# A change to a kernel

A Trainium2 kernel in Tile for eight cores. Each change is traced through the code before it is run; then its result is given, and at the end why.

## The inputs

From the reference program:

~~~python
kernel_name = 'mk_xattn_ffn_d1_seqx_r2_aa3513'
~~~

The reference program's inputs, by name, type and shape, before any split over the cores:

~~~text
x: bfloat16 [8, 512, 512]
ctx_1024: bfloat16 [8, 77, 512]
L0_xattn_Wq: bfloat16 [512, 512]
L0_xattn_bq: bfloat16 [512]
L0_xattn_Wk: bfloat16 [512, 512]
L0_xattn_bk: bfloat16 [512]
L0_xattn_Wv: bfloat16 [512, 512]
L0_xattn_bv: bfloat16 [512]
L0_xattn_Wo: bfloat16 [512, 512]
L0_xattn_bo: bfloat16 [512]
L0_ffn_ln1_weight: bfloat16 [512]
L0_ffn_ln1_bias: bfloat16 [512]
L0_ffn_ln2_weight: bfloat16 [512]
L0_ffn_ln2_bias: bfloat16 [512]
L0_ffn_qkv_weight: bfloat16 [768, 512]
L0_ffn_proj_weight: bfloat16 [512, 512]
L0_ffn_router_weight: bfloat16 [512, 8]
L0_ffn_moe_w1: bfloat16 [8, 512, 1024]
L0_ffn_moe_w2: bfloat16 [8, 1024, 512]
~~~

## The kernel

This version passes the check below. Parts that the changes do not touch are left out, as marked.

~~~python
import concourse.bass as bass
from concourse import mybir
from concourse.masks import make_identity
AF = mybir.ActivationFunctionType
OP = mybir.AluOpType
F32 = mybir.dt.float32
BF = mybir.dt.bfloat16
I32 = mybir.dt.int32
U32 = mybir.dt.uint32
ET = mybir.EngineType
AX = mybir.AxisListType
GROUP = [list(range(8))]
EPS = 1e-5
CAP = 1280.0
NEG = -1.0e30
SCALE = 1.0 / (32.0 ** 0.5)
HALF = 256
def input_shard_spec():
    return {}
def kernel(tc, ins, outs):
    nc = tc.nc
    out = outs[0]
    V, S, G, PE = nc.vector, nc.scalar, nc.gpsimd, nc.tensor
    x_rows = ins["x"].rearrange("s (q r) d -> (s q) r d", r=32)
    ctx_rows = ins["ctx_1024"].rearrange("s k d -> (s k) d")
# ... lines 26 to 39 stand in the diff
        V.memset(ones[:], 1.0)
        tri = cp.tile([128, 128], BF, name="tri")
        V.memset(tri[:], 1.0)
        G.affine_select(tri[:], tri[:], pattern=[[1, 128]], compare_op=OP.is_gt, fill=0.0, base=0, channel_multiplier=-1)
        iota256 = cp.tile([128, HALF], BF, name="iota256")
        G.iota(iota256[:], pattern=[[1, HALF]], base=0, channel_multiplier=0, allow_small_or_imprecise_dtypes=True)
        iotaf = cp.tile([128, HALF], F32, name="iotaf")
        G.iota(iotaf[:], pattern=[[1, HALF]], base=0, channel_multiplier=0, allow_small_or_imprecise_dtypes=True)
        iota8 = cp.tile([128, 8], F32, name="iota8")
        G.iota(iota8[:], pattern=[[1, 8]], base=0, channel_multiplier=0, allow_small_or_imprecise_dtypes=True)
        pi = cp.tile([128, 1], I32, name="pi")
        G.iota(pi[:], pattern=[[0, 1]], base=0, channel_multiplier=1)
        pil = cp.tile([128, 1], I32, name="pil")
        V.tensor_scalar(pil[:], pi[:], 15, None, op0=OP.bitwise_and)
        psi = cp.tile([128, 1], I32, name="psi")
        V.tensor_scalar(psi[:], pi[:], 4, None, op0=OP.arith_shift_right)
        pf = cp.tile([128, 3], F32, name="pf")
        V.tensor_copy(pf[:, 0:1], pil[:])
        V.tensor_copy(pf[:, 1:2], psi[:])
        V.tensor_copy(pf[:, 2:3], pi[:])
        cs = cp.tile([128, 8, 16], F32, name="cs")
        G.iota(cs[:], pattern=[[1, 8], [0, 16]], base=0, channel_multiplier=0, allow_small_or_imprecise_dtypes=True)
        cil = cp.tile([128, 8, 16], F32, name="cil")
        G.iota(cil[:], pattern=[[0, 8], [1, 16]], base=0, channel_multiplier=0, allow_small_or_imprecise_dtypes=True)
        V.tensor_scalar(cs[:], cs[:], pf[:, 1:2], None, op0=OP.is_ge)
        V.tensor_scalar(cil[:], cil[:], pf[:, 0:1], None, op0=OP.is_equal)
        V.tensor_tensor(cs[:], cs[:], cil[:], op=OP.mult)
        maskB = cp.tile([128, 128], BF, name="maskB")
        V.tensor_scalar(maskB[:], cs[:].rearrange("p a b -> p (a b)"), 1.0, -NEG, op0=OP.subtract, op1=OP.mult)
# ... lines 69 to 131 stand in the diff
            bq, bk = vecs[:, 0:4], vecs[:, 4:8]
            l1w, l1b, l2w, l2b = vecs[:, 8:12], vecs[:, 12:16], vecs[:, 16:20], vecs[:, 20:24]
            KW = 4 * 77
            kvm = a1.tile([128, KW + 528], BF, name="kvm")
            G.memset(kvm[:, KW:], 0.0)
            vm = kvm[:, KW:].rearrange("p (h d) -> p h d", h=16)
            G.memset(vm[0:77, :, 32:33], 1.0)
            ctxT = a1.tile([128, 4, 77], BF, name="ctxT")
            b = bank(BF, 1024)
            for k in range(4):
                PE.transpose(b[:, k * 128 : k * 128 + 77], ctx[:, k * 128 : k * 128 + 128], ident[0:77, 0:77])
            V.tensor_copy(ctxT[:], b[:, 0:512].rearrange("p (k c) -> p k c", k=4)[:, :, 0:77])
# ... lines 144 to 157 stand in the diff
            kva = a1.tile([128, 8, KW + 528], BF, name="kva")
# ... lines 159 to 194 stand in the diff
                for q in range(2):
                    a3 = av[q][:, 0:264].rearrange("p (h d) -> p h d", h=8)
                    rr = rall[:, grp, 8 * q : 8 * q + 8]
                    V.reciprocal(rr, a3[:, :, 32])
                    V.tensor_tensor(
# ... lines 200 to 209 stand in the diff
                            c = (u * 4 + m) * 64
                            PE.matmul(
# ... lines 212 to 225 stand in the diff
                        PE.matmul(
                            av[h // 8][64 * u : 64 * u + 64, (h % 8) * 33 : (h % 8) * 33 + 33],
                            pts[h % 4][:, c : c + 64],
# ... lines 229 to 286 stand in the diff
                        qkT[32 * g : 32 * g + 32, 0:4, t * 128 : t * 128 + 128], start=False, stop=True,
                    )
# ... lines 289 to 328 stand in the diff
        for t in range(4):
            V.max(m8[:, t, :], lg[:, t, :])
            V.max_index(ix[:, t, :], m8[:, t, :], lg[:, t, :])
        ixf = kp.tile([128, 4, 2], F32, name="ixf")
        V.tensor_copy(ixf[:], ix[:, :, 0:2])
        oh = [kp.tile([128, 4, 8], F32, name=f"oh{i}") for i in range(2)]
        for i in range(2):
            V.tensor_tensor(oh[i][:], iota8[:].unsqueeze(1).to_broadcast([128, 4, 8]), ixf[:, :, i : i + 1].to_broadcast([128, 4, 8]), op=OP.is_equal)
        M = kp.tile([128, 4, 8], F32, name="M")
        V.tensor_tensor(M[:], oh[0][:], oh[1][:], op=OP.add)
        Ms = kp.tile([128, 3, 8], BF, name="Ms")
        V.tensor_tensor(Ms[:, 0:2, :], M[:, bass.ds(0, 2, step=2), :], M[:, bass.ds(1, 2, step=2), :], op=OP.add)
        V.tensor_tensor(Ms[:, 2, :], Ms[:, 0, :], Ms[:, 1, :], op=OP.add)
        b = bank()
        PE.matmul(b[:, 0:16], tri[:], Ms[:, 0:2, :].rearrange("p a e -> p (a e)"), start=True, stop=True)
        PE.matmul(b[:, 16:32], ones[:], Ms[:, 0:2, :].rearrange("p a e -> p (a e)"), start=True, stop=True)
        cf = kp.tile([1, 3, 16], F32, name="cf")
        ci = kp.tile([1, 16, 3], I32, name="ci")
        V.tensor_scalar(cf[:, 0, :], b[0:1, 16:32], 1.0, None, op0=OP.max)
        V.tensor_scalar(cf[:, 1, :], b[0:1, 16:32], 128.0, 127.0, op0=OP.is_gt, op1=OP.mult)
        V.tensor_scalar(cf[:, 2, :], b[0:1, 16:32], 128.0, 511.0, op0=OP.is_gt, op1=OP.mult)
        V.tensor_scalar(cf[:, 1:3, :], cf[:, 1:3, :], 1.0, None, op0=OP.add)
        V.tensor_copy(ci[:], cf[:].rearrange("p a b -> p b a"))
        R = kp.tile([128, 4, 8], F32, name="R")
        R4 = R[:].rearrange("p (a u) e -> p a u e", u=2)
        M4 = M[:].rearrange("p (a u) e -> p a u e", u=2)
        rk = b[:, 0:16].rearrange("p (a e) -> p a e", a=2)
        V.tensor_scalar(R4[:, :, 0, :], rk, 1.0, None, op0=OP.add)
        V.tensor_tensor(R4[:, :, 1, :], R4[:, :, 0, :], M4[:, :, 0, :], op=OP.add)
        V.tensor_tensor(R[:], R[:], M[:], op=OP.mult)
        V.tensor_scalar(R[:], R[:], -1.0, None, op0=OP.add)
        allc = kp.tile([128, 8, 8], BF, name="allc")
        with tc.collective(replica_groups=GROUP, shared_outs=[allc[:]], sems=1) as cc:
            (recv,) = cc.sems
            inc = cc.remote_dma_broadcast_einops(allc[:], Ms[:, 2, :], remote_sem=recv, repeat="R p e -> S p R e")
            cc.wait_inc(recv, inc, acquire=[allc[:]])
# ... lines 365 to 367 left out
        S.activation(ee[:], dd[:], AF.Exp)
        p1 = kp.tile([128, 4, 1], F32, name="p1")
        V.tensor_scalar(p1[:], ee[:], 1.0, None, op0=OP.add)
        V.reciprocal(p1[:], p1[:])
        p2 = kp.tile([128, 4, 1], F32, name="p2")
        V.tensor_tensor(p2[:], p1[:], ee[:], op=OP.mult)
        pe_ = kp.tile([128, 4, 8], F32, name="pe_")
        V.tensor_tensor(oh[0][:], oh[0][:], p1[:].to_broadcast([128, 4, 8]), op=OP.mult)
        V.tensor_tensor(oh[1][:], oh[1][:], p2[:].to_broadcast([128, 4, 8]), op=OP.mult)
        V.tensor_tensor(pe_[:], oh[0][:], oh[1][:], op=OP.add)
        pre = kp.tile([128, 4, 8], F32, name="pre")
        V.memset(pre[:, 0, :], 0.0)
        for t in range(3):
            V.tensor_tensor(pre[:, t + 1, :], pre[:, t, :], M[:, t, :], op=OP.add)
        tot = kp.tile([128, 8], F32, name="tot")
        V.tensor_reduce(tot[:], allc[:].rearrange("p r e -> p e r"), axis=AX.X, op=OP.add)
        totb = kp.tile([128, 8], BF, name="totb")
        V.tensor_copy(totb[:], tot[:])
        lessc = kp.tile([128, 8, 8], F32, name="lessc")
        V.tensor_tensor(lessc[:], allc[:], less[:].unsqueeze(2).to_broadcast([128, 8, 8]), op=OP.mult)
        lsum = kp.tile([128, 8], F32, name="lsum")
        V.tensor_reduce(lsum[:], lessc[:].rearrange("p r e -> p e r"), axis=AX.X, op=OP.add)
        b = bank()
        PE.matmul(b[:, 0:8], tri[:], totb[:], start=True, stop=True)
        V.tensor_tensor(lsum[:], lsum[:], b[:, 0:8], op=OP.add)
        ok = kp.tile([128, 4, 8], F32, name="ok")
        V.tensor_tensor(ok[:], pre[:], lsum[:].unsqueeze(1).to_broadcast([128, 4, 8]), op=OP.add)
        V.tensor_scalar(ok[:], ok[:], CAP, None, op0=OP.is_lt)
        TW = kp.tile([128, 4, 8, 3], BF, name="TW")
        V.tensor_tensor(TW[:, :, :, 2], pe_[:], ok[:], op=OP.mult)
# ... lines 398 to 514 stand in the diff
~~~

## The check

Each version is built for the chip and then run in the instruction-level simulator with its race detector on. The run must end, and the outputs must be finite and agree with the reference within bounds. A version can fail by a data race, a semaphore race, a deadlock, NaN or inf, wrong values, a read of memory that it has not written, or a refusal by the build. The simulator fills memory that was never written with NaN and refuses most reads of bytes that still belong to an earlier tile. Tile gives a tile its slot at its first write; tiles of one tag take their slots in the order in which the code first writes them, while other ready work may be reordered; a deadlock over slots is found when the kernel is built.

## Change 1, to the kernel above

~~~diff
--- before.py
+++ after.py
@@ -26,14 +26,16 @@
     pid = nc.partition_id()
     with (
         tc.sbuf_pool(name="const", bufs=1) as cp,
-        tc.sbuf_pool(name="wts", bufs=4) as wp,
+        tc.sbuf_pool(name="wts", bufs=6) as wp,
         tc.sbuf_pool(name="keep", bufs=1) as kp,
         tc.psum_pool(name="ps", bufs=1) as pp,
     ):
         nbank = [0]
-        def bank(dtype=F32, n=512):
-            nbank[0] += 1
-            return pp.tile([128, n], dtype, name=f"b{nbank[0] % 8}")
+        def bank(dtype=F32, n=512, i=None):
+            if i is None:
+                nbank[0] = (nbank[0] + 1) % 8
+                i = nbank[0]
+            return pp.tile([128, n], dtype, name=f"b{i}")
         ident = cp.tile([128, 128], BF, name="ident")
         make_identity(nc, ident[:])
         ones = cp.tile([128, 128], BF, name="ones")
@@ -69,63 +71,50 @@
         mall = cp.tile([77, 8, 3, 4], BF, name="mall")
         V.memset(mall[:], 0.0)
         G.affine_select(mall[:], mall[:], pattern=[[4, 8], [32, 3], [1, 4]], compare_op=OP.is_ge, fill=NEG, base=0, channel_multiplier=-1)
-        maskX = cp.tile([77, 12], BF, name="maskX")
+        maskX = cp.tile([77, 64], BF, name="maskX")
+        V.memset(maskX[:], 0.0)
         pid_p = G.partition_id()
-        G.tensor_copy(maskX[:], mall[:, bass.ds(pid_p, 1), :, :].rearrange("p a b c -> p (a b c)"))
+        G.tensor_copy(maskX[:, 0:12], mall[:, bass.ds(pid_p, 1), :, :].rearrange("p a b c -> p (a b c)"))
         fall = cp.tile([128, 8, 8], F32, name="fall")
         V.memset(fall[:], 1.0)
         G.affine_select(fall[:], fall[:], pattern=[[1, 8], [-1, 8]], compare_op=OP.is_gt, fill=0.0, base=0, channel_multiplier=0)
         less = cp.tile([128, 8], F32, name="less")
         G.tensor_copy(less[:], fall[:, bass.ds(pid_p, 1), :].rearrange("p a b -> p (a b)"))
-        mhalf = cp.tile([128, 1], F32, name="mhalf")
+        mhalf = cp.tile([128, 4], F32, name="mhalf")
         V.memset(mhalf[:], -0.5)
         rows = kp.tile([24, 128], BF, name="rows")
         xt = kp.tile([128, 4, 512], BF, name="xt")
-        nc.sync.dma_start(xt[:], x_rows[:, bass.ds(pid * 4, 4), :])
-        for i, n in enumerate(["L0_xattn_bq", "L0_xattn_bk", "L0_ffn_ln1_weight", "L0_ffn_ln1_bias", "L0_ffn_ln2_weight", "L0_ffn_ln2_bias"]):
-            nc.scalar.dma_start(rows[4 * i : 4 * i + 4, :], ins[n].rearrange("(m p) -> m p", p=128))
         resid = kp.tile([128, 4, 512], F32, name="resid")
         z = kp.tile([128, 4, 512], BF, name="z")
         vecs = kp.tile([128, 24], F32, name="vecs")
         rw = kp.tile([128, 4, 8], BF, name="rw")
+        lg = kp.tile([128, 4, 8], F32, name="lg")
         with tc.sbuf_pool(name="A", bufs=1) as ap_:
-          a1_cm = tc.sbuf_pool(name="A1", bufs=1)
-          a1 = a1_cm.__enter__()
-          if True:
+            a1_cm = tc.sbuf_pool(name="A1", bufs=1)
+            a1 = a1_cm.__enter__()
             ctx = a1.tile([77, 512], BF, name="ctx")
-            nc.sync.dma_start(ctx[:], ins["ctx_1024"][bass.ds(pid, 1), :, :].rearrange("a k d -> (a k) d"))
-            wx = {}
-            for n in ["Wk", "Wv", "Wq", "Wo"]:
-                wx[n] = (ap_ if n == "Wo" else a1).tile([128, 4, 512], BF, name=n)
-                nc.sync.dma_start(wx[n][:], ins["L0_xattn_" + n].rearrange("(k p) d -> p k d", p=128))
+            wk = a1.tile([128, 4, 512], BF, name="wA")
+            wv = ap_.tile([128, 4, 512], BF, name="wB")
+            wq = a1.tile([128, 4, 512], BF, name="wq")
             bvb = ap_.tile([128, 512], BF, name="bvb")
+            bob = ap_.tile([128, 512], BF, name="bob")
+            qkvr = a1.tile([128, 6, 512], BF, name="qkvr")
+            def wview(n):
+                return ins[n].rearrange("(k p) d -> p k d", p=128)
+            qv = ins["L0_ffn_qkv_weight"].rearrange("(g c d) h -> g d c h", g=4, c=6, d=32)
+            for i, n in enumerate(["L0_xattn_bq", "L0_xattn_bk", "L0_ffn_ln1_weight", "L0_ffn_ln1_bias", "L0_ffn_ln2_weight", "L0_ffn_ln2_bias"]):
+                nc.scalar.dma_start(rows[4 * i : 4 * i + 4, :], ins[n].rearrange("(m p) -> m p", p=128))
             nc.scalar.dma_start(bvb[:], ins["L0_xattn_bv"][:].partition_broadcast(128))
-            bob = ap_.tile([128, 512], BF, name="bob")
             nc.scalar.dma_start(bob[:], ins["L0_xattn_bo"][:].partition_broadcast(128))
-            nc.scalar.dma_start(rw[:], ins["L0_ffn_router_weight"].rearrange("(k p) e -> p k e", p=128))
-            qkvr = a1.tile([128, 6, 512], BF, name="qkvr")
-            qv = ins["L0_ffn_qkv_weight"].rearrange("(g c d) h -> g d c h", g=4, c=6, d=32)
-            for g in range(4):
-                nc.sync.dma_start(qkvr[32 * g : 32 * g + 32, :, :], qv[g])
-            prr = a1.tile([128, 4, 512], BF, name="prr")
-            nc.sync.dma_start(prr[:], ins["L0_ffn_proj_weight"].rearrange("(k p) d -> p k d", p=128))
-            w1s, w2s = [], []
-            for e in range(8):
-                a = wp.tile([128, 4, 1024], BF, name="w1")
-                nc.sync.dma_start(a[:], ins["L0_ffn_moe_w1"][e].rearrange("(k p) f -> p k f", p=128))
-                b = wp.tile([128, 8, 512], BF, name="w2")
-                nc.sync.dma_start(b[:], ins["L0_ffn_moe_w2"][e].rearrange("(k p) f -> p k f", p=128))
-                w1s.append(a)
-                w2s.append(b)
-            def bnorm(src, tag):
-                st = ap_.tile([128, 6], F32, name="st" + tag)
-                V.bn_stats(st[:], src)
-                mv = ap_.tile([128, 2], F32, name="mv" + tag)
-                V.bn_aggr(mv[:], st[:])
-                r = ap_.tile([128, 1], F32, name="rs" + tag)
-                V.tensor_scalar(r[:], mv[:, 1:2], EPS, None, op0=OP.add)
-                G.tensor_tensor(r[:], r[:], mhalf[:], op=OP.pow)
-                return mv, r
+            nc.scalar.dma_start(rw[:], wview("L0_ffn_router_weight"))
+            with tc.manual_schedule(engines={ET.SP}):
+                nc.sync.dma_start(ctx[:], ins["ctx_1024"][bass.ds(pid, 1), :, :].rearrange("a k d -> (a k) d"))
+                nc.sync.dma_start(wk[:], wview("L0_xattn_Wk"))
+                nc.sync.dma_start(wv[:], wview("L0_xattn_Wv"))
+                nc.sync.dma_start(xt[:], x_rows[:, bass.ds(pid * 4, 4), :])
+                nc.sync.dma_start(wq[:], wview("L0_xattn_Wq"))
+                for g in range(4):
+                    nc.sync.dma_start(qkvr[32 * g : 32 * g + 32, :, :], qv[g])
             b = bank(BF, 1024)
             PE.transpose(b[:, 0:24], rows[:], ident[0:24, 0:24])
             V.tensor_copy(vecs[:], b[:, 0:24])
@@ -144,14 +133,14 @@
             b = bank()
             for m in range(4):
                 for k in range(4):
-                    PE.matmul(b[:, m * 77 : m * 77 + 77], wx["Wk"][:, k, m * 128 : m * 128 + 128], ctxT[:, k, :], start=(k == 0), stop=(k == 3))
+                    PE.matmul(b[:, m * 77 : m * 77 + 77], wk[:, k, m * 128 : m * 128 + 128], ctxT[:, k, :], start=(k == 0), stop=(k == 3))
             V.tensor_tensor(
                 kvm[:, 0:KW].rearrange("p (m c) -> p m c", m=4), b[:, 0:KW].rearrange("p (m c) -> p m c", m=4),
                 bk.unsqueeze(2).to_broadcast([128, 4, 77]), op=OP.add,
             )
             b = bank()
             for k in range(4):
-                PE.matmul(b[0:77, :], ctxT[:, k, :], wx["Wv"][:, k, :], start=(k == 0), stop=(k == 3))
+                PE.matmul(b[0:77, :], ctxT[:, k, :], wv[:, k, :], start=(k == 0), stop=(k == 3))
             V.tensor_tensor(
                 vm[0:77, :, 0:32], b[0:77, :].rearrange("p (h d) -> p h d", h=16), bvb[0:77, :].rearrange("p (h d) -> p h d", h=16), op=OP.add,
             )
@@ -159,36 +148,59 @@
             with tc.collective(replica_groups=GROUP, shared_outs=[kva[:]], sems=1) as cc:
                 inc = cc.remote_dma_broadcast_einops(kva[:], kvm[:], remote_sem=cc.sems[0], repeat="R p f -> S p R f")
                 cc.wait_inc(cc.sems[0], inc, acquire=[kva[:]])
+            wo = ap_.tile([128, 4, 512], BF, name="wB")
+            prr = a1.tile([128, 4, 512], BF, name="wA")
+            V.tensor_copy(wo[0:1, 0, 0:1], kvm[0:1, KW : KW + 1])
+            w1s, w2s = [], []
+            with tc.manual_schedule(engines={ET.SP}):
+                nc.sync.dma_start(wo[:], wview("L0_xattn_Wo"))
+                nc.sync.dma_start(prr[:], wview("L0_ffn_proj_weight"))
+                for e in range(8):
+                    a = wp.tile([128, 4, 1024], BF, name="w1")
+                    nc.sync.dma_start(a[:], ins["L0_ffn_moe_w1"][e].rearrange("(k p) f -> p k f", p=128))
+                    b = wp.tile([128, 8, 512], BF, name="w2")
+                    nc.sync.dma_start(b[:], ins["L0_ffn_moe_w2"][e].rearrange("(k p) f -> p k f", p=128))
+                    w1s.append(a)
+                    w2s.append(b)
+            def stats(src, mv):
+                st = ap_.tile([128, 6], F32, name=f"st{nbank[0] % 2}")
+                V.bn_stats(st[:], src)
+                V.bn_aggr(mv, st[:])
             xnT = a1.tile([128, 4, 128, 4], BF, name="xnT")
-            for t in range(4):
-                mv, r = bnorm(xt[:, t, :], f"a{t}")
-                xn = a1.tile([128, 512], BF, name=f"xn{t}")
-                V.tensor_scalar(xn[:], xt[:, t, :], mv[:, 0:1], r[:], op0=OP.subtract, op1=OP.mult)
+            mva = ap_.tile([128, 4, 2], F32, name="mva")
+            ra = ap_.tile([128, 4], F32, name="ra")
+            for t in range(4):
+                st = ap_.tile([128, 6], F32, name=f"sta{t}")
+                V.bn_stats(st[:], xt[:, t, :])
+                V.bn_aggr(mva[:, t, :], st[:])
+                if t % 2 == 1:
+                    V.tensor_scalar(ra[:, t - 1 : t + 1], mva[:, t - 1 : t + 1, 1], EPS, None, op0=OP.add)
+                    G.tensor_tensor(ra[:, t - 1 : t + 1], ra[:, t - 1 : t + 1], mhalf[:, 0:2], op=OP.pow)
+            for t in range(4):
+                xn = a1.tile([128, 512], BF, name=f"xn{t % 2}")
+                V.tensor_scalar(xn[:], xt[:, t, :], mva[:, t, 0:1], ra[:, t : t + 1], op0=OP.subtract, op1=OP.mult)
                 b = bank(BF, 1024)
                 for k in range(4):
                     PE.transpose(b[:, k * 128 : k * 128 + 128], xn[:, k * 128 : k * 128 + 128], ident[:])
-                S.copy(xnT[:, :, :, t], b[:, 0:512].rearrange("p (k c) -> p k c", k=4))
-            x1 = ap_.tile([128, 4, 512], F32, name="x1")
-            for t in range(4):
-                G.tensor_tensor(x1[:, t, :], xt[:, t, :], bob[:], op=OP.add)
+                (V.tensor_copy if t % 2 else S.copy)(xnT[:, :, :, t], b[:, 0:512].rearrange("p (k c) -> p k c", k=4))
             QT = a1.tile([128, 4, 512], BF, name="QT")
             for m in range(4):
                 b = bank()
                 for k in range(4):
-                    PE.matmul(b[:], wx["Wq"][:, k, m * 128 : m * 128 + 128], xnT[:, k, :, :].rearrange("p c t -> p (c t)"), start=(k == 0), stop=(k == 3))
-                S.activation(QT[:, m, :], b[:], AF.Identity, bias=bq[:, m : m + 1])
+                    PE.matmul(b[:], wq[:, k, m * 128 : m * 128 + 128], xnT[:, k, :, :].rearrange("p c t -> p (c t)"), start=(k == 0), stop=(k == 3))
+                if m % 2:
+                    V.tensor_scalar(QT[:, m, :], b[:], bq[:, m : m + 1], None, op0=OP.add)
+                else:
+                    S.activation(QT[:, m, :], b[:], AF.Identity, bias=bq[:, m : m + 1])
+            x1 = ap_.tile([128, 4, 512], F32, name="x1")
+            for t in range(4):
+                G.tensor_tensor(x1[:, t, :], xt[:, t, :], bob[:], op=OP.add)
             WT = ap_.tile([128, 4, 6, 128], BF, name="WT")
             for k in range(4):
                 b = bank(BF, 1024)
                 for c in range(6):
                     PE.transpose(b[:, c * 128 : c * 128 + 128], qkvr[:, c, k * 128 : k * 128 + 128], ident[:])
-                S.copy(WT[:, k, :, :].rearrange("p c d -> p (c d)"), b[:, 0:768])
-            PT = ap_.tile([128, 4, 512], BF, name="PT")
-            for m in range(4):
-                b = bank(BF, 1024)
-                for o in range(4):
-                    PE.transpose(b[:, o * 128 : o * 128 + 128], prr[:, o, m * 128 : m * 128 + 128], ident[:])
-                S.copy(PT[:, m, :], b[:, 0:512])
+                V.tensor_copy(WT[:, k, :, :].rearrange("p c d -> p (c d)"), b[:, 0:768])
             aoT = ap_.tile([128, 4, 512], BF, name="aoT")
             rall = ap_.tile([128, 8, 16], F32, name="rall")
             def normalise(av, grp, ao):
@@ -200,10 +212,11 @@
                         ao[:, 256 * q : 256 * q + 256].rearrange("p (h d) -> p h d", h=8), a3[:, :, 0:32],
                         rr.unsqueeze(2).to_broadcast([128, 8, 32]), op=OP.mult,
                     )
-            for sp in range(4):
+            def xscores(sp):
                 pts = []
                 for j in range(4):
-                    b = bank()
+                    b = bank(i=j)
+                    PE.matmul(b[0:77, :], ident[0:77, 0:77], maskX[:].unsqueeze(1).to_broadcast([77, 8, 64]), start=True, stop=False)
                     for u in range(2):
                         s = 2 * sp + u
                         for m in range(4):
@@ -212,14 +225,14 @@
                                 b[0:77, c : c + 64],
                                 kva[32 * j : 32 * j + 32, s, m * 77 : m * 77 + 77],
                                 QT[32 * j : 32 * j + 32, m, s * 64 : s * 64 + 64],
-                                start=True, stop=True,
+                                start=False, stop=(u == 1 and m == 3),
                             )
-                    bm = b[0:77, :].rearrange("p (u i) -> p u i", u=8)[:, :, 0:12]
-                    V.tensor_tensor(bm, bm, maskX[:].unsqueeze(1).to_broadcast([77, 8, 12]), op=OP.add)
-                    pt = a1.tile([77, 512], BF, name=f"pt{j}")
+                    pt = a1.tile([77, 512], BF, name=f"pt{sp % 2}{j}")
                     S.activation(pt[:], b[0:77, :], AF.Exp, scale=SCALE)
                     pts.append(pt)
-                av = [bank(), bank()]
+                return pts
+            def xvalues(sp, pts):
+                av = [bank(i=4), bank(i=5)]
                 for h in range(16):
                     for u in range(2):
                         c = (u * 4 + h // 4) * 64
@@ -229,58 +242,84 @@
                             kva[0:77, 2 * sp + u, KW + h * 33 : KW + h * 33 + 33],
                             start=True, stop=True, tile_position=(0, 64 * u),
                         )
-                ao = a1.tile([128, 512], BF, name=f"ao{sp}")
+                ao = a1.tile([128, 512], BF, name=f"ao{sp % 2}")
                 normalise(av, sp, ao)
-                b = bank(BF, 1024)
+                return ao
+            def xtrans(sp, ao):
+                b = bank(BF, 1024, i=6)
                 for m in range(4):
                     PE.transpose(b[:, m * 128 : m * 128 + 128], ao[:, m * 128 : m * 128 + 128], ident[:])
                 V.tensor_copy(aoT[:, :, sp * 128 : sp * 128 + 128], b[:, 0:512].rearrange("p (m c) -> p m c", m=4))
+            PT = ap_.tile([128, 4, 512], BF, name="PT")
+            pend = xscores(0)
+            for sp in range(4):
+                nxt = xscores(sp + 1) if sp < 3 else None
+                ao = xvalues(sp, pend)
+                b = bank(BF, 1024, i=7)
+                for o in range(4):
+                    PE.transpose(b[:, o * 128 : o * 128 + 128], prr[:, o, sp * 128 : sp * 128 + 128], ident[:])
+                V.tensor_copy(PT[:, sp, :], b[:, 0:512])
+                xtrans(sp, ao)
+                pend = nxt
             a1_cm.__exit__(None, None, None)
             a2_cm = tc.sbuf_pool(name="A2", bufs=1, reuse_waits="tile")
             a2 = a2_cm.__enter__()
             hid = ap_.tile([128, 4, 512], F32, name="hid")
             lnT = a2.tile([128, 4, 512], BF, name="lnT")
-            for t in range(4):
-                b = bank()
-                for k in range(4):
-                    PE.matmul(b[:], aoT[:, k, bass.ds(t, 128, step=4)], wx["Wo"][:, k, :], start=(k == 0), stop=(k == 3))
-                V.tensor_tensor(x1[:, t, :], b[:], x1[:, t, :], op=OP.add)
-                mv, r = bnorm(x1[:, t, :], f"b{t}")
-                V.tensor_scalar(hid[:, t, :], x1[:, t, :], mv[:, 0:1], r[:], op0=OP.subtract, op1=OP.mult)
-                r2 = ap_.tile([128, 1], F32, name=f"r2{t}")
-                V.scalar_tensor_tensor(r2[:], mv[:, 1:2], r[:], r[:], op0=OP.mult, op1=OP.mult)
-                V.tensor_scalar(r2[:], r2[:], EPS, None, op0=OP.add)
-                G.tensor_tensor(r2[:], r2[:], mhalf[:], op=OP.pow)
+            mvb = ap_.tile([128, 4, 2], F32, name="mvb")
+            rb = ap_.tile([128, 4, 2], F32, name="rb")
+            nmr = ap_.tile([128, 4], F32, name="nmr")
+            pj = []
+            for t in range(4):
+                b = bank(i=t)
+                for k in range(4):
+                    PE.matmul(b[:], aoT[:, k, bass.ds(t, 128, step=4)], wo[:, k, :], start=(k == 0), stop=(k == 3))
+                pj.append(b)
+            for t in range(4):
+                V.tensor_tensor(x1[:, t, :], pj[t][:], x1[:, t, :], op=OP.add)
+                st = ap_.tile([128, 6], F32, name=f"stb{t}")
+                V.bn_stats(st[:], x1[:, t, :])
+                V.bn_aggr(mvb[:, t, :], st[:])
+                V.tensor_scalar(rb[:, t, 0:1], mvb[:, t, 1:2], EPS, None, op0=OP.add)
+                V.tensor_scalar(rb[:, t, 1:2], mvb[:, t, 1:2], 1.0 + EPS, EPS * EPS, op0=OP.mult, op1=OP.add)
+                G.tensor_tensor(rb[:, t, :], rb[:, t, :], mhalf[:, 0:2], op=OP.pow)
+            for t in range(4):
                 ln1 = a2.tile([128, 512], BF, name=f"ln1{t}")
-                S.activation(ln1[:], hid[:, t, :], AF.Copy, scale=r2[:])
-                b = bank(BF, 1024)
+                V.tensor_scalar(ln1[:], x1[:, t, :], mvb[:, t, 0:1], rb[:, t, 1:2], op0=OP.subtract, op1=OP.mult)
+                V.tensor_scalar(nmr[:, t : t + 1], mvb[:, t, 0:1], rb[:, t, 0:1], -1.0, op0=OP.mult, op1=OP.mult)
+                b = bank(BF, 1024, i=4 + t)
                 for k in range(4):
                     PE.transpose(b[:, k * 128 : k * 128 + 128], ln1[:, k * 128 : k * 128 + 128], ident[:])
                 for k in range(4):
-                    if k < 2:
+                    if k < 1:
                         V.tensor_scalar(lnT[:, k, t * 128 : t * 128 + 128], b[:, k * 128 : k * 128 + 128], l1w[:, k : k + 1], l1b[:, k : k + 1], op0=OP.mult, op1=OP.add)
                     else:
                         S.activation(lnT[:, k, t * 128 : t * 128 + 128], b[:, k * 128 : k * 128 + 128], AF.Identity, scale=l1w[:, k : k + 1], bias=l1b[:, k : k + 1])
             qkT = a2.tile([128, 5, 512], BF, name="qkT")
-            for c in [4, 0, 1, 2, 3]:
-                b = bank()
-                for k in range(4):
-                    PE.matmul(b[:], WT[:, k, c, :], lnT[:, k, :], start=(k == 0), stop=(k == 3))
-                S.copy(qkT[:, c, :], b[:])
             VS = a2.tile([128, 4, 4, 33], BF, name="VS")
             V.memset(VS[:, :, :, 32:33], 1.0)
-            b = bank()
+            for i, c in enumerate([4, 0, 1, 2, 3]):
+                b = bank(i=i % 4)
+                for k in range(4):
+                    PE.matmul(b[:], WT[:, k, c, :], lnT[:, k, :], start=(k == 0), stop=(k == 3))
+                if i % 2:
+                    V.tensor_copy(qkT[:, c, :], b[:])
+                else:
+                    S.copy(qkT[:, c, :], b[:])
+            b = bank(i=4)
             for t in range(4):
                 for k in range(4):
                     PE.matmul(b[:, t * 128 : t * 128 + 128], lnT[:, k, t * 128 : t * 128 + 128], WT[:, k, 5, :], start=(k == 0), stop=(k == 3))
-            for t in range(4):
-                V.tensor_copy(VS[:, t, :, 0:32], b[:, t * 128 : t * 128 + 128].rearrange("p (g d) -> p g d", g=4))
-            lg = kp.tile([128, 4, 8], F32, name="lg")
+            V.tensor_copy(VS[:, :, :, 0:32], b[:].rearrange("p (t g d) -> p t g d", t=4, g=4))
+            for t in range(4):
+                S.activation(hid[:, t, :], x1[:, t, :], AF.Identity, scale=rb[:, t, 0:1], bias=nmr[:, t : t + 1])
             h1 = hid
-            for t in range(4):
+            mvc = ap_.tile([128, 4, 2], F32, name="mvc")
+            rc = ap_.tile([128, 4], F32, name="rc")
+            def sscores(t):
                 pts = []
                 for g in range(4):
-                    b = bank()
+                    b = bank(i=g)
                     PE.matmul(b[:], ident[:], maskB[:].unsqueeze(1).to_broadcast([128, 4, 128]), start=True, stop=False)
                     PE.matmul(
                         b[:], qkT[32 * g : 32 * g + 32, 4, t * 128 : t * 128 + 128],
@@ -289,40 +328,58 @@
                     pt = a2.tile([128, 512], BF, name=f"pu{t % 2}{g}")
                     S.activation(pt[:], b[:], AF.Exp, scale=SCALE)
                     pts.append(pt)
-                av = [bank(), bank()]
+                return pts
+            def svalues(t, pts):
+                av = [bank(i=4), bank(i=5)]
                 for h in range(16):
                     g, m = h // 4, h % 4
                     PE.matmul(
                         av[h // 8][:, (h % 8) * 33 : (h % 8) * 33 + 33], pts[g][:, m * 128 : m * 128 + 128], VS[:, t, g, :],
                         start=True, stop=True,
                     )
-                ao = a2.tile([128, 512], BF, name=f"ap{t}")
+                ao = a2.tile([128, 512], BF, name=f"ap{t % 2}")
                 normalise(av, 4 + t, ao)
-                b = bank(BF, 1024)
+                b = bank(BF, 1024, i=6)
                 for m in range(4):
                     PE.transpose(b[:, m * 128 : m * 128 + 128], ao[:, m * 128 : m * 128 + 128], ident[:])
-                ao2 = a2.tile([128, 4, 128], BF, name=f"ao2{t}")
-                V.tensor_copy(ao2[:].rearrange("p m c -> p (m c)"), b[:, 0:512])
-                b = bank()
+                ao2 = a2.tile([128, 4, 128], BF, name=f"ao2{t % 2}")
+                S.copy(ao2[:].rearrange("p m c -> p (m c)"), b[:, 0:512])
+                return ao2
+            def sproj(t, ao2):
+                b = bank(i=7)
                 for m in range(4):
                     PE.matmul(b[:], ao2[:, m, :], PT[:, m, :], start=(m == 0), stop=(m == 3))
                 V.tensor_tensor(h1[:, t, :], b[:], hid[:, t, :], op=OP.add)
+                st = ap_.tile([128, 6], F32, name=f"stc{t}")
+                V.bn_stats(st[:], h1[:, t, :])
+                V.bn_aggr(mvc[:, t, :], st[:])
+                V.tensor_scalar(rc[:, t : t + 1], mvc[:, t, 1:2], EPS, None, op0=OP.add)
+                G.tensor_tensor(rc[:, t : t + 1], rc[:, t : t + 1], mhalf[:, 0:1], op=OP.pow)
                 G.tensor_tensor(resid[:, t, :], h1[:, t, :], x1[:, t, :], op=OP.add)
-                mv, r = bnorm(h1[:, t, :], f"c{t}")
-                V.tensor_scalar(z[:, t, :], h1[:, t, :], mv[:, 0:1], r[:], op0=OP.subtract, op1=OP.mult)
-                b = bank(BF, 1024)
+            def slogits(t):
+                V.tensor_scalar(z[:, t, :], h1[:, t, :], mvc[:, t, 0:1], rc[:, t : t + 1], op0=OP.subtract, op1=OP.mult)
+                b = bank(BF, 1024, i=6)
                 for k in range(4):
                     PE.transpose(b[:, k * 128 : k * 128 + 128], z[:, t, k * 128 : k * 128 + 128], ident[:])
-                xT = a2.tile([128, 4, 128], BF, name=f"xT{t}")
-                for k in range(4):
-                    if k < 2:
+                xT = a2.tile([128, 4, 128], BF, name=f"xT{t % 2}")
+                for k in range(4):
+                    if k < 1:
                         V.tensor_scalar(xT[:, k, :], b[:, k * 128 : k * 128 + 128], l2w[:, k : k + 1], l2b[:, k : k + 1], op0=OP.mult, op1=OP.add)
                     else:
                         S.activation(xT[:, k, :], b[:, k * 128 : k * 128 + 128], AF.Identity, scale=l2w[:, k : k + 1], bias=l2b[:, k : k + 1])
-                b = bank()
+                b = bank(i=7)
                 for k in range(4):
                     PE.matmul(b[:, 0:8], xT[:, k, :], rw[:, k, :], start=(k == 0), stop=(k == 3))
                 V.tensor_copy(lg[:, t, :], b[:, 0:8])
+            pend = sscores(0)
+            for t in range(4):
+                nxt = sscores(t + 1) if t < 3 else None
+                ao2 = svalues(t, pend)
+                sproj(t, ao2)
+                if t > 0:
+                    slogits(t - 1)
+                pend = nxt
+            slogits(3)
             a2_cm.__exit__(None, None, None)
         m8 = kp.tile([128, 4, 8], F32, name="m8")
         ix = kp.tile([128, 4, 8], U32, name="ix")
@@ -398,117 +455,145 @@
         V.tensor_copy(TW[:, :, :, 0], pf[:, 2:3].unsqueeze(1).to_broadcast([128, 4, 8]))
         for t in range(4):
             V.memset(TW[:, t, :, 1], float(128 * (t % 2)))
-        with tc.sbuf_pool(name="B", bufs=1) as bp, tc.sbuf_pool(name="B2", bufs=2) as b2, tc.sbuf_pool(name="By", bufs=9) as by:
+        with tc.sbuf_pool(name="B", bufs=1) as bp, tc.sbuf_pool(name="By", bufs=4) as by:
             yT = [bp.tile([128, 4, HALF], BF, name=f"yT{i}") for i in range(2)]
             for i in range(2):
                 G.memset(yT[i][:], 0.0)
             every = bp.tile([128, 8, 4, 512], BF, name="every")
             out_rows = out.rearrange("s (q r) d -> (s q) r d", r=32).rearrange("p (c t) d -> p c t d", t=4)
-            weights = [(w1s, w2s, list(range(8)))]
-            for hf in range(2):
-                t0 = 2 * hf
-                if hf == 1:
-                    order = list(range(7, -1, -1))
-                    for e in order[4:]:
-                        a = wp.tile([128, 4, 1024], BF, name="w1")
-                        nc.sync.dma_start(a[:], ins["L0_ffn_moe_w1"][e].rearrange("(k p) f -> p k f", p=128))
-                        b = wp.tile([128, 8, 512], BF, name="w2")
-                        nc.sync.dma_start(b[:], ins["L0_ffn_moe_w2"][e].rearrange("(k p) f -> p k f", p=128))
-                        w1s[e], w2s[e] = a, b
-                else:
-                    order = list(range(8))
-                ys, ws = [], []
-                for n, e in enumerate(order):
-                    rp, rpt, rpw = PE.shape_register(e), PE.shape_register(8 + e), PE.shape_register(16 + e)
-                    rv, rvw = V.shape_register(e), V.shape_register(8 + e)
-                    rs = S.shape_register(e)
-                    skip = "the counts were clamped when they were stored"
-                    cv = ci[0:1, 8 * hf + e, :]
-                    _, (c, w128, w512) = nc.values_load_multi_w_load_instructions(cv, engines=[ET.PE], min_val=1, max_val=512, skip_runtime_bounds_check_because=skip)
-                    PE.move_shape([rp, rpt, rpw], [[(1, c)], [(1, w128)], [(1, w512)]])
-                    _, (c, w128, w512) = nc.values_load_multi_w_load_instructions(cv, engines=[ET.DVE], min_val=1, max_val=512, skip_runtime_bounds_check_because=skip)
-                    V.move_shape([rv, rvw], [[(1, c)], [(1, w512)]])
-                    _, (c,) = nc.values_load_multi_w_load_instructions(ci[0:1, 8 * hf + e, 0:1], engines=[ET.Activation], min_val=1, max_val=512, skip_runtime_bounds_check_because=skip)
-                    S.move_shape([rs], [[(1, c), (HALF, 2)]])
-                    ST = by.tile([128, 2, HALF], BF, name="ST")
+            skip = "the counts were clamped when they were stored"
+            steps = [(0, e) for e in range(8)] + [(1, e) for e in range(7, -1, -1)]
+            st = {}
+            def dispatch(n):
+                hf, e = steps[n]
+                d = st[n] = {}
+                q = n % 4
+                rp, rpt, rpw = PE.shape_register(q), PE.shape_register(8 + q), PE.shape_register(16 + q)
+                rv, rvw = V.shape_register(q), V.shape_register(8 + q)
+                rs = S.shape_register(q)
+                cv = ci[0:1, 8 * hf + e, :]
+                _, (c, w128, w512) = nc.values_load_multi_w_load_instructions(cv, engines=[ET.PE], min_val=1, max_val=512, skip_runtime_bounds_check_because=skip)
+                PE.move_shape([rp, rpt, rpw], [[(1, c)], [(1, w128)], [(1, w512)]])
+                _, (c, w128, w512) = nc.values_load_multi_w_load_instructions(cv, engines=[ET.DVE], min_val=1, max_val=512, skip_runtime_bounds_check_because=skip)
+                V.move_shape([rv, rvw], [[(1, c)], [(1, w512)]])
+                _, (c,) = nc.values_load_multi_w_load_instructions(ci[0:1, 8 * hf + e, 0:1], engines=[ET.Activation], min_val=1, max_val=512, skip_runtime_bounds_check_because=skip)
+                S.move_shape([rs], [[(1, c), (HALF, 2)]])
+                d.update(rp=rp, rpt=rpt, rpw=rpw, rv=rv, rvw=rvw, rs=rs, e=e, hf=hf)
+                ST = by.tile([128, 2, HALF], BF, name="ST")
+                for u in range(2):
+                    V.tensor_scalar(ST[:, u, :], iota256[:], R[:, 2 * hf + u, e : e + 1], None, op0=OP.is_equal)
+                X = bp.tile([128, 4, HALF], BF, name=f"xe{n % 2}")
+                for kk in range(2):
+                    b = bank(i=2)
+                    for k2 in range(2):
+                        k = 2 * kk + k2
+                        for u in range(2):
+                            PE.matmul(
+                                b[:, k2 * HALF : k2 * HALF + HALF].shape_from_register(rp), z[:, 2 * hf + u, k * 128 : k * 128 + 128],
+                                ST[:, u, :].shape_from_register(rp), start=(u == 0), stop=(u == 1),
+                            )
+                    for k2 in range(2):
+                        k = 2 * kk + k2
+                        V.tensor_scalar(
+                            X[:, k, :].shape_from_register(rv), b[:, k2 * HALF : k2 * HALF + HALF].shape_from_register(rv),
+                            l2w[:, k : k + 1], l2b[:, k : k + 1], op0=OP.mult, op1=OP.add,
+                        )
+                d.update(ST=ST, X=X)
+            def fc1(n):
+                d = st[n]
+                H = d["H"] = bp.tile([128, 8, HALF], BF, name=f"hT{n % 2}")
+                for ff in range(4):
+                    b = bank(i=3 + ff % 2)
+                    for f2 in range(2):
+                        f = 2 * ff + f2
+                        for k in range(4):
+                            PE.matmul(
+                                b[:, f2 * HALF : f2 * HALF + HALF].shape_from_register(d["rp"]), w1s[d["e"]][:, k, f * 128 : f * 128 + 128],
+                                d["X"][:, k, :].shape_from_register(d["rp"]), start=(k == 0), stop=(k == 3),
+                            )
+                    S.activation(
+                        H[:, 2 * ff : 2 * ff + 2, :].rearrange("p a b -> p (a b)").shape_from_register(d["rs"]),
+                        b[:].shape_from_register(d["rs"]), AF.Gelu_apprx_tanh,
+                    )
+            def fc2(n):
+                d = st[n]
+                Y = yT[n % 2]
+                for hh in range(2):
+                    b = bank(i=5 + hh)
+                    for h2 in range(2):
+                        h = 2 * hh + h2
+                        for f in range(8):
+                            PE.matmul(
+                                b[:, h2 * HALF : h2 * HALF + HALF].shape_from_register(d["rp"]), w2s[d["e"]][:, f, h * 128 : h * 128 + 128],
+                                d["H"][:, f, :].shape_from_register(d["rp"]), start=(f == 0), stop=(f == 7),
+                            )
+                    S.activation(
+                        Y[:, 2 * hh : 2 * hh + 2, :].rearrange("p a b -> p (a b)").shape_from_register(d["rs"]),
+                        b[:].shape_from_register(d["rs"]), AF.Copy,
+                    )
+            def weigh(n):
+                d = st[n]
+                hf, e = d["hf"], d["e"]
+                b = bank(i=7)
+                for j in range(2):
                     for u in range(2):
-                        V.tensor_scalar(ST[:, u, :], iota256[:], R[:, t0 + u, e : e + 1], None, op0=OP.is_equal)
-                    X = b2.tile([128, 4, HALF], BF, name="xe")
-                    for kk in range(2):
-                        b = bank()
-                        for k2 in range(2):
-                            k = 2 * kk + k2
-                            for u in range(2):
-                                PE.matmul(
-                                    b[:, k2 * HALF : k2 * HALF + HALF].shape_from_register(rp), z[:, t0 + u, k * 128 : k * 128 + 128],
-                                    ST[:, u, :].shape_from_register(rp), start=(u == 0), stop=(u == 1),
-                                )
-                        for k2 in range(2):
-                            k = 2 * kk + k2
-                            V.tensor_scalar(
-                                X[:, k, :].shape_from_register(rv), b[:, k2 * HALF : k2 * HALF + HALF].shape_from_register(rv),
-                                l2w[:, k : k + 1], l2b[:, k : k + 1], op0=OP.mult, op1=OP.add,
-                            )
-                    H = b2.tile([128, 8, HALF], BF, name="hT")
-                    for ff in range(4):
-                        b = bank()
-                        for f2 in range(2):
-                            f = 2 * ff + f2
-                            for k in range(4):
-                                PE.matmul(
-                                    b[:, f2 * HALF : f2 * HALF + HALF].shape_from_register(rp), w1s[e][:, k, f * 128 : f * 128 + 128],
-                                    X[:, k, :].shape_from_register(rp), start=(k == 0), stop=(k == 3),
-                                )
-                        S.activation(
-                            H[:, 2 * ff : 2 * ff + 2, :].rearrange("p a b -> p (a b)").shape_from_register(rs),
-                            b[:].shape_from_register(rs), AF.Gelu_apprx_tanh,
-                        )
-                    Y = yT[n % 2]
-                    for hh in range(2):
-                        b = bank()
-                        for h2 in range(2):
-                            h = 2 * hh + h2
-                            for f in range(8):
-                                PE.matmul(
-                                    b[:, h2 * HALF : h2 * HALF + HALF].shape_from_register(rp), w2s[e][:, f, h * 128 : h * 128 + 128],
-                                    H[:, f, :].shape_from_register(rp), start=(f == 0), stop=(f == 7),
-                                )
-                        S.activation(
-                            Y[:, 2 * hh : 2 * hh + 2, :].rearrange("p a b -> p (a b)").shape_from_register(rs),
-                            b[:].shape_from_register(rs), AF.Copy,
-                        )
-                    y = by.tile([128, 2, 512], BF, name="y")
-                    b = bank(BF, 1024)
-                    for h in range(4):
-                        PE.transpose(b[:, h * 128 : h * 128 + 128], Y[:, h, 0:128], ident[:])
-                    V.tensor_copy(y[:, 0, :], b[:, 0:512])
-                    b = bank(BF, 1024)
-                    for h in range(4):
-                        PE.matmul(b[:, h * 128 : h * 128 + 128].shape_from_register(rpt), Y[:, h, 128:256], ident[:].shape_from_register(rpt), start=True, stop=True, is_transpose=True)
-                    V.tensor_copy(y[:, 1, :].shape_from_register(rvw), b[:, 0:512].shape_from_register(rvw))
-                    ys.append(y)
-                    b = bank()
-                    for j in range(2):
+                        PE.matmul(b[:, 4 * j : 4 * j + 3], d["ST"][:, u, j * 128 : j * 128 + 128], TW[:, 2 * hf + u, e, :], start=(u == 0), stop=(u == 1))
+                tk = by.tile([128, 2, 3], F32, name="tk")
+                V.tensor_copy(tk[:], b[:, 0:8].rearrange("p (j c) -> p j c", j=2)[:, :, 0:3])
+                V.tensor_tensor(tk[:, :, 0:1], tk[:, :, 0:1], tk[:, :, 1:2], op=OP.add)
+                W = d["W"] = by.tile([128, 2, HALF], BF, name="W")
+                V.tensor_scalar(W[:, 0, :], iotaf[:], tk[:, 0, 0:1], tk[:, 0, 2:3], op0=OP.is_equal, op1=OP.mult)
+                G.tensor_scalar(W[:, 1, :], iotaf[:], tk[:, 1, 0:1], tk[:, 1, 2:3], op0=OP.is_equal, op1=OP.mult)
+            def back(n):
+                d = st[n]
+                Y = yT[n % 2]
+                y = d["y"] = by.tile([128, 2, 512], BF, name="y")
+                b = bank(BF, 1024, i=7)
+                for h in range(4):
+                    PE.transpose(b[:, h * 128 : h * 128 + 128], Y[:, h, 0:128], ident[:])
+                for h in range(4):
+                    PE.matmul(b[:, 512 + h * 128 : 640 + h * 128].shape_from_register(d["rpt"]), Y[:, h, 128:256], ident[:].shape_from_register(d["rpt"]), start=True, stop=True, is_transpose=True)
+                V.tensor_copy(y[:, 0, :], b[:, 0:512])
+                V.tensor_copy(y[:, 1, :].shape_from_register(d["rvw"]), b[:, 512:1024].shape_from_register(d["rvw"]))
+            acc = {}
+            def combine(n):
+                d = st.pop(n)
+                first, last = n % 8 == 0, n % 8 == 7
+                if first:
+                    acc[0], acc[1] = bank(i=0), bank(i=1)
+                for u in range(2):
+                    PE.matmul(acc[u][:], d["W"][:, 0, u * 128 : u * 128 + 128], d["y"][:, 0, :], start=first, stop=False)
+                    PE.matmul(acc[u][:].shape_from_register(d["rpw"]), d["W"][:, 1, u * 128 : u * 128 + 128], d["y"][:, 1, :].shape_from_register(d["rpw"]), start=False, stop=last)
+                if last:
+                    t0 = 2 * d["hf"]
+                    with tc.collective(replica_groups=GROUP, shared_outs=[every[:, :, t0, :], every[:, :, t0 + 1, :]], sems=2) as cc:
                         for u in range(2):
-                            PE.matmul(b[:, 4 * j : 4 * j + 3], ST[:, u, j * 128 : j * 128 + 128], TW[:, t0 + u, e, :], start=(u == 0), stop=(u == 1))
-                    tk = by.tile([128, 2, 3], F32, name="tk")
-                    V.tensor_copy(tk[:], b[:, 0:8].rearrange("p (j c) -> p j c", j=2)[:, :, 0:3])
-                    V.tensor_tensor(tk[:, :, 0:1], tk[:, :, 0:1], tk[:, :, 1:2], op=OP.add)
-                    W = by.tile([128, 2, HALF], BF, name="W")
-                    V.tensor_scalar(W[:, 0, :], iotaf[:], tk[:, 0, 0:1], tk[:, 0, 2:3], op0=OP.is_equal, op1=OP.mult)
-                    G.tensor_scalar(W[:, 1, :], iotaf[:], tk[:, 1, 0:1], tk[:, 1, 2:3], op0=OP.is_equal, op1=OP.mult)
-                    ws.append(W)
-                with tc.collective(replica_groups=GROUP, shared_outs=[every[:, :, t0, :], every[:, :, t0 + 1, :]], sems=2) as cc:
-                    for u in range(2):
-                        t = t0 + u
-                        b = bank()
-                        for n in range(8):
-                            PE.matmul(b[:], ws[n][:, 0, u * 128 : u * 128 + 128], ys[n][:, 0, :], start=(n == 0), stop=False)
-                        for n, e in enumerate(order):
-                            r1 = PE.shape_register(16 + e)
-                            PE.matmul(b[:].shape_from_register(r1), ws[n][:, 1, u * 128 : u * 128 + 128], ys[n][:, 1, :].shape_from_register(r1), start=False, stop=(n == 7))
-                        fin = bp.tile([128, 512], BF, name=f"fin{t}")
-                        V.tensor_tensor(fin[:], b[:], resid[:, t, :], op=OP.add)
-                        inc = cc.remote_dma_broadcast_einops(every[:, :, t, :], fin[:], remote_sem=cc.sems[u], repeat="R p f -> S p R f")
-                        cc.wait_inc(cc.sems[u], inc, acquire=[every[:, :, t, :]])
-                        nc.sync.dma_start(out_rows[:, :, t, :], every[:, :, t, :])
+                            t = t0 + u
+                            fin = bp.tile([128, 512], BF, name=f"fin{t}")
+                            V.tensor_tensor(fin[:], acc[u][:], resid[:, t, :], op=OP.add)
+                            inc = cc.remote_dma_broadcast_einops(every[:, :, t, :], fin[:], remote_sem=cc.sems[u], repeat="R p f -> S p R f")
+                            cc.wait_inc(cc.sems[u], inc, acquire=[every[:, :, t, :]])
+                            nc.sync.dma_start(out_rows[:, :, t, :], every[:, :, t, :])
+            def reload(e):
+                a = wp.tile([128, 4, 1024], BF, name="w1")
+                nc.sync.dma_start(a[:], ins["L0_ffn_moe_w1"][e].rearrange("(k p) f -> p k f", p=128))
+                b = wp.tile([128, 8, 512], BF, name="w2")
+                nc.sync.dma_start(b[:], ins["L0_ffn_moe_w2"][e].rearrange("(k p) f -> p k f", p=128))
+                w1s[e], w2s[e] = a, b
+            N = len(steps)
+            dispatch(0)
+            for n in range(N + 3):
+                if n + 1 < N:
+                    dispatch(n + 1)
+                if n < N:
+                    fc1(n)
+                if 1 <= n <= N:
+                    fc2(n - 1)
+                    weigh(n - 1)
+                if 2 <= n <= N + 1:
+                    back(n - 2)
+                if n >= 3:
+                    combine(n - 3)
+                if n == 7:
+                    reload(1)
+                    reload(0)
~~~

### Trace

1. The hunks, in order.
 - Pools: `wts` goes from 4 to 6 slots; `bank()` takes an explicit bank `i`.
 - Masks: `maskX` grows to [77, 64]; `mhalf` becomes 4 wide.
 - Loads: SP loads go under `manual_schedule`; Wk and `prr` share tag `wA`, Wv and Wo share `wB`; a one-element copy touches `wo`.
 - Norms: statistics are batched in `mva/mvb/mvc` and `ra/rb/rc`; engines move between S and V.
 - Attention: the X mask becomes a matmul; scores run one step ahead; banks are 0-3 scores, 4/5 values, 6/7 rest.
 - MoE: 16 steps are pipelined as dispatch, fc1, fc2, weigh, back, combine; shape registers are indexed by `n % 4`; accumulators sit in banks 0/1; `By` has 4 slots; `reload(1)`, `reload(0)` come at n=7.

2. Does the larger `wts` fit? Bytes per partition, padded to 32.
 - const: 4384.
 - wts: 6·(8192+8192) = 98304.
 - keep: 16928 for the big tiles and `lg`, 1376 for the routing tiles, about 1056 for the rest, taking the two tiles of the omitted lines (`dd`, `ee`) at 32 each: 19360.
 - A: 6144 + 192 + 31232 + 416 = 37984. `stats` is never called and adds no tile.
 - A1: 1024+4096+4096+6144+1696+640+13376+4096+2048+4096+8192+2048 = 51552.
 - Sum: 211584. The Trainium skill gives about 208 KiB usable, 212992. It fits by about 1,200, a thin margin. A2 is 28704, and B plus By is 53248+16512 = 69760, less than A plus A1 (89536).

3. Can the SP order deadlock over weight slots? Experts 0-5 fill six slots. `w1` for e=6 waits for fc1(0), and e=7 for fc1(1). The SP items that fc1(0) needs (`ctx`, `wk`, `wv`, `xt`, `wq`, `qkvr`, `wo`, `prr`) all precede. `wo` waits on `V.tensor_copy(wo[0:1, 0, 0:1], kvm[...])`, which needs the Wv matmuls and V's write of `vm`; `prr` needs the Wk matmuls. None waits on a later SP item, so there is no cycle.

4. Reloads: at n=7 the live experts are 2-7. `reload(1)` needs one release. Steps 8 to 13 use e = 7 down to 2; e1 and e0 come at steps 14 and 15. Whichever live tile frees, its readers do not depend on the reload. Even a strict rotation would wait for e2 (step 13) before step 14, and e3 (step 12) before step 15. `w1s[1]`, `w1s[0]` are rebound after fc2(0) and fc2(1) were written. Nothing is stuck.

5. X mask as matmul: `ident[0:77, 0:77]` against maskX broadcast to [77, 8, 64] writes all 512 columns with start=True, setting the bits; the eight score matmuls add with start=False. Column 64·(4u+m)+i gets the mask at i<12, as the old add did; zeros lie elsewhere through `V.memset(maskX[:], 0.0)`. 0·(-1e30) is finite. Could row tiles collide in the bank? The score matmuls of bank j all use rows 32j; only the mask matmul spans more rows, in another tile size. The Trainium skill's warning concerns row tiles of one tiling mode, which these are not; the collision it measured needs two tiles of the same mode.
 The matmul with the last `stop` writes only columns 448-511; the skill states `last_mm` has no observable effect on hardware.

6. Attention trips. `xscores(0)` writes pt0j, `xscores(1)` pt1j, and `xscores(2)`, called at sp=1, reuses pt0j after `xvalues(0)` was written. Bank 0-3 tiles are freed by their Exp. The last trip passes `nxt = None`. The self-attention loop has the same shape: `pu{t % 2}{g}`, banks 4-7, and `slogits(t-1)` after `sproj(t)`, with `slogits(3)` last. Every `lg[:, t, :]` is written.

7. Norm algebra: formerly r=(v+e)^-½ and r2=(v·r²+e)^-½. The product r·r2 is (v(1+e)+e²)^-½, exactly `rb[..., 1]`. `nmr` = -mean·r, so hid = x1·r + nmr. `mhalf[:, 0:2]` is filled by its memset. These agree.

8. MoE buffers at iteration n: `xe` of step n+1 reuses step n-1's, read by fc1 at n-1. `hT` of n reuses n-2's, read by fc2 at n-1. `yT[(n-1)%2]` was last read by back(n-3) at n-1. ST lives from n+1 to n-1, and W and y reach n-3: four slots suffice. `yT` is zeroed first, so stale columns stay finite and W zeros them.
 Bank 7 alternates weigh and back; in `back` 1024 BF elements are exactly 2 KiB. Banks 0 and 1 hold `acc` from combine(0) to combine(7), and the new pair at combine(8) waits for the `fin` reads.

9. Shape registers: are four sets enough? At iteration n, `dispatch(n+1)` moves set (n+1)%4 before `combine(n-3)`, and (n-3)%4 is the same set. fc2 (distance 2) and back (distance 3) are safe, but combine reads `d["rpw"]` at distance 4. Example: at n=3 dispatch(4) overwrites register 16+0 and then combine(0) uses it. So combine(m) runs with step m+4's `w512` for m up to 11. At n=15 no dispatch follows, so combine(12) to combine(15) see their own values.

10. What does that alter? `w512` takes two values: `is_gt` 128 times 511, plus 1, hence 1 or 512. If both steps are at most 128 tokens, both are 1 and nothing changes. If only step m+4 exceeds 128, combine(m) reads `y[:, 1, 1:512]` that back(m) did not write. If only step m exceeds it, columns are lost. So a fault needs an expert receiving more than 128 of one core's 256 tokens in a half.

11. How likely is that? Two choices of eight over 256 tokens give 64 on average; capacity 1280 of a mean 1024 fits near balance. More than half of a half-block on one expert would need strong skew. The input draw is not printed, so this cannot be settled fully, but the typical value keeps every `w512` at 1.

12. Forecast: the riskiest new access is `combine` through the overwritten `rpw`. It is a real latent fault, closed for balanced routing by `128.0, 511.0, op0=OP.is_gt`, which yields 1 in all steps. The tight space sum comes next. The remaining places close, so a pass is expected, with an unwritten `y` read as the likeliest failure.

Verdict before the run: it passes the check (chance of passing: 70 in 100).

### Result

The version read memory that it had not written, or went out of bounds.

~~~text
concourse.bass_interp.WorkerFailure: Worker process crashed during simulation: 5 (exit code 1), 8 (exit code 1)
Worker 5 raised RuntimeError: Attempt to read data for sbuf tensor y_3168 (id: 246) accessed memory that's potentially conflicting with
- kva_243 (line 147, id: 40)
- xnT_289 (line 169, id: 59)
(The other workers' errors are in this exception's `raised`, and on stderr.)
~~~

## Trying a fix

Step 9 found this fault: `q = n % 4` gives `combine` step m+4's `rpw`. The read of `y_3168` on worker 5 is step 10's unwritten `y[:, 1, 1:512]`; those bytes still belong to `kva_243` and `xnT_289`. Worker 8's own message is not shown.

~~~diff
--- before.py
+++ after.py
@@ -468,5 +468,5 @@
                 hf, e = steps[n]
                 d = st[n] = {}
-                q = n % 4
+                q = n % 8
                 rp, rpt, rpw = PE.shape_register(q), PE.shape_register(8 + q), PE.shape_register(16 + q)
                 rv, rvw = V.shape_register(q), V.shape_register(8 + q)
~~~

With eight sets, register set m % 8 is next moved by dispatch(m+8), in iteration m+7, while combine(m) is written in iteration m+3. So PE reads `y` with the width V wrote, and lost columns are cured too. The indices reach 23 on PE, 15 on V and 7 on S, exactly those of the passing kernel, and no SBUF is added. What remains is a second fault hidden behind the crash, such as a race in the new pipeline. Chance of passing: 85 in 100.

The patched version passed the check.

The run confirms that eight sets remove the refused read; the patched version was not run on a chip. The patch cures the fault: `combine(m)` now reads with step m's own width, heavy or light. It gives up only the change's reuse of four sets; the pipeline and its call order stay. The uses in `fc2` and `back` already fitted four sets, so no other printed use of a shape register needs mending.

## Why change 1 failed

A shape register gives the width it holds when its user runs, so a step's set must outlive that step's last use, here `combine`. Before the change the sets were indexed by expert, `PE.shape_register(16 + e)`. Each of a half's eight experts had its own, and the next half moved them only after this half's combining matmuls.

On a chip, the light step's `W[:, 1, :]` is all zeros, so finite stale values add nothing. In the opposite case, a heavy m at most 11 with a light m+4, 511 columns lose their contribution: wrong output. Whether these inputs reach that case is not run.

The trace in hindsight. Step 9 found the fault exactly and step 10 gave the reported read. Step 11 dismissed them: "64 on average" and "capacity 1280 of a mean 1024 fits near balance". A mean bounds no single count, and `CAP` only limits which tokens keep weight; it says nothing of skew. Eight cores, two halves and eight experts make 128 counts, and one of them above 128, at a step from 4 to 15 with a light step four earlier, is enough. `max_val=512`, `128.0, 511.0, op0=OP.is_gt` and the separate second half of `y` show a kernel built for counts above 128. Step 12's "yields 1 in all steps" had no line behind it.

Step 10 also missed that the unwritten columns meet zero weights, which separates the checker's refusal from wrong output.

Step 5 leaned too far on the measured pair: the Trainium skill's PSUM page also quotes a wider rule, that different row tiles cannot access one bank at the same time. The patched version keeps those matmuls, and its pass does not settle that point for a chip.

To carry over. When a loop with per-step shape registers is pipelined, compare the number of register sets with the distance, in the order of the calls, from a step's move to its last use. Do not excuse an overwritten data-dependent width by an average of unprinted inputs.
